# A change to a kernel

A Trainium2 kernel in Tile for eight cores. Each change is traced through the code before it is run; then its result is given, and at the end why.

## The inputs

From the reference program:

~~~python
kernel_name = 'mk_adj_preln_d1_adj_r2_b00a43'
_drawn_inputs = setup_float32
def setup_float32(seed: int=0):
    np.random.seed(seed)
    _w = jnp.asarray
    def _rec_inputs():
        import jax
        import jax.numpy as jnp
        _gk = jax.random.key(0)
        x = 0.0001732 + 1 * jax.random.normal(jax.random.fold_in(_gk, 1), (5120, 64), jnp.float32)
        _a = jax.random.bernoulli(jax.random.fold_in(_gk, 2), 0.00078125, (5120, 5120))
        _af = _a.astype(jnp.float32)
        _af = _af * jax.random.uniform(jax.random.fold_in(_gk, 3), (5120, 5120), jnp.float32, 0.05, 0.02)
        adj = _af
        return (x, adj)
    x, adj = _rec_inputs()
    def _L0_gnn_setup():
        import jax, jax.numpy as jnp
        import numpy as np
        N_USERS = 2048
        N_ITEMS = 3072
        EMB = 64
        LN_EPS = 1e-05
        key = jax.random.key(0)
        ks = jax.random.split(key, 10)
        N = N_USERS + N_ITEMS
        ego = jax.random.normal(ks[0], (N, EMB), jnp.float32)
        adj = (jax.random.uniform(ks[1], (N, N), jnp.float32) < 0.01).astype(jnp.float32) * 0.02
        xav = float(np.sqrt(6.0 / (EMB + EMB)))
        W_u = jax.random.uniform(ks[2], (EMB, EMB), jnp.float32, -xav, xav)
        W_i = jax.random.uniform(ks[3], (EMB, EMB), jnp.float32, -xav, xav)
        diag_u = jax.random.uniform(ks[4], (N_USERS,), jnp.float32, 0.99, 1.01)
        diag_i = jax.random.uniform(ks[5], (N_ITEMS,), jnp.float32, 0.99, 1.01)
        par_u = jax.random.uniform(ks[6], (2,), jnp.float32, 0.0, 0.99)
        par_i = jax.random.uniform(ks[7], (2,), jnp.float32, 0.0, 0.99)
        ln_gamma = jnp.ones((EMB,), jnp.float32)
        ln_beta = jnp.zeros((EMB,), jnp.float32)
        return {'ego_embeddings': ego, 'adj': adj, 'W_u': W_u, 'diag_u': diag_u, 'par_u': par_u, 'W_i': W_i, 'diag_i': diag_i, 'par_i': par_i, 'ln_gamma': ln_gamma, 'ln_beta': ln_beta}
    _L0_gnn_all = _L0_gnn_setup()
    _L0_gnn_in = {k: v for k, v in _L0_gnn_all.items() if k in ('W_u', 'diag_u', 'par_u', 'W_i', 'diag_i', 'par_i', 'ln_gamma', 'ln_beta')}
    del _L0_gnn_all
    return {'x': x, 'adj': adj, 'L0_gnn_W_u': _L0_gnn_in['W_u'], 'L0_gnn_diag_u': _L0_gnn_in['diag_u'], 'L0_gnn_par_u': _L0_gnn_in['par_u'], 'L0_gnn_W_i': _L0_gnn_in['W_i'], 'L0_gnn_diag_i': _L0_gnn_in['diag_i'], 'L0_gnn_par_i': _L0_gnn_in['par_i'], 'L0_gnn_ln_gamma': _L0_gnn_in['ln_gamma'], 'L0_gnn_ln_beta': _L0_gnn_in['ln_beta']}
def setup_float32(seed=0):
    import zlib
    import numpy as np
    out = dict(_drawn_inputs(seed))
    spreads = {'L0_gnn_ln_gamma': (1.0, 0.2), 'L0_gnn_ln_beta': (0.0, 0.1)}
    factors = {'L0_gnn_diag_u': 8.0, 'L0_gnn_W_i': 2.767, 'L0_gnn_diag_i': 8.0}
    for name, (base, spread) in spreads.items():
        noise = np.random.default_rng([zlib.crc32(name.encode()), seed]).standard_normal(out[name].shape)
        drawn = base * np.exp(spread * noise) if base else spread * noise
        out[name] = jnp.asarray(drawn.astype(out[name].dtype))
    for name, factor in factors.items():
        out[name] = (out[name] * factor).astype(out[name].dtype)
    return out
def setup_inputs():
    return {k: jnp.asarray(v).astype(jnp.bfloat16) for k, v in setup_float32(0).items()}
~~~

## The kernel

This version passes the check below.

~~~python
import ml_dtypes
import numpy as np
from concourse import bass, mybir
from concourse.kernels.custom_comms.operand import get_peer_info
from concourse.libnrt import ArmIdentity
BF = mybir.dt.bfloat16
F32 = mybir.dt.float32
ALU = mybir.AluOpType
ACTF = mybir.ActivationFunctionType
P = 128
E = 64
NU, N = 2048, 5120
KD = 32
KN = 8
NB = KD * P
EPS = 1e-5
CHUNKS = ((0, 384), (384, 256))
def input_shard_spec():
    return {"adj": (None, ("core_a", "core_b", "hbm"))}
def cent_const():
    c = np.kron(np.eye(2), np.eye(E) - 1.0 / E)
    return c.astype(ml_dtypes.bfloat16)
def kernel(tc, ins, outs):
    nc = tc.nc
    x, adj, out = ins["x"], ins["adj"], outs[0]
    cent_c = nc.inline_tensor(cent_const(), name="cent_c")
    xd = x[0:NB, :].rearrange("(h p n) f -> p h n f", h=2, n=KD // 2)
    xo_d = x[0:NB, :].rearrange("(h p m d) f -> m p d h f", h=2, m=2, d=8)
    xn = x[NB:N, :].rearrange("(p k) f -> p k f", k=KN)
    du, di = ins["L0_gnn_diag_u"], ins["L0_gnn_diag_i"]
    dud = du[:].rearrange("(p n) -> p n", n=KD // 2)
    did = di[0 : NB - NU].rearrange("(p n) -> p n", n=KD // 2)
    din = di[NB - NU : N - NU].rearrange("(p k) -> p k", k=KN)
    ad = adj[0:NB, :].rearrange("(h p n) w -> h p n w", h=2, n=KD // 2)
    an = adj[NB:N, :].rearrange("(p k) w -> p k w", k=KN)
    def after(ins, *prev):
        for p in prev:
            tc.add_manual_dep(
                ins.ins, p.ins.name,
                mybir.DependencyInfo(mybir.DependencyClass.Sync, mybir.DependencyReason.DATA), reason="load order")
    with tc.sbuf_pool(name="sb", bufs=1) as sb, \
         tc.psum_pool(name="ph", bufs=1) as ph, \
         tc.psum_pool(name="pt", bufs=1) as pt:
        e_mine = sb.tile([P, 5, E], BF, name="e_mine")
        e_all = sb.tile([P, 8, 5, E], BF, name="e_all")
        width = (2 * E, 2 * E, E)
        h_part = [sb.tile([P, 8, w], BF, name=f"h_part{i}") for i, w in enumerate(width + (2 * E,))]
        h_recv = [sb.tile([P, 8, w], BF, name=f"h_recv{i}") for i, w in enumerate(width + (2 * E,))]
        y_mine = [sb.tile([P, E], BF, name=f"y_mine{i}") for i in range(5)]
        y_all = [sb.tile([P, 8, E], BF, name=f"y_all{i}") for i in range(5)]
        with tc.collective(
            replica_groups=[list(range(8))],
            shared_outs=[e_all[:]] + [t[:] for t in h_recv + y_all],
            sems=15,
        ) as cc, tc.manual_schedule():
            s_e, s_h, s_y, s_l = cc.sems[0], cc.sems[1:5], cc.sems[5:10], cc.sems[10]
            s_u = ((cc.sems[11], cc.sems[12]), (cc.sems[13], cc.sems[14]))
            x5 = sb.tile([P, 5, E], BF, name="x5")
            a_sb = [sb.tile([P, KD + KN, w], BF, name=f"a{c}") for c, (c0, w) in enumerate(CHUNKS)]
            def load_adj(c, k, n):
                c0, w = CHUNKS[c]
                src = ad[k // 16, :, k % 16 : k % 16 + n, c0 : c0 + w] if k < KD else an[:, k - KD : k - KD + n, c0 : c0 + w]
                return nc.sync.dma_start(out=a_sb[c][:, k : k + n, :], in_=src)
            eps_t = sb.tile([P, 1], F32, name="eps_t")
            nc.vector.memset(eps_t[:], EPS)
            wbd = sb.tile([P, 2, P], BF, name="wbd")
            nc.vector.memset(wbd[:], 0.0)
            ident = sb.tile([P, P], BF, name="ident")
            ones = sb.tile([P, P], BF, name="ones")
            nc.vector.memset(ones[:], 1.0)
            cent = sb.tile([P, P], BF, name="cent")
            sel = sb.tile([P, 4, 4, 32], BF, name="sel")
            dall = sb.tile([P, KD + KN], BF, name="dall")
            par = sb.tile([P, 4], BF, name="par")
            gb = sb.tile([P, 2, E], BF, name="gb")
            wtmp = sb.tile([E, 2, E], BF, name="wtmp")
            pu, pi = ins["L0_gnn_par_u"], ins["L0_gnn_par_i"]
            warm = sb.tile([P, 1], F32, name="warm")
            load_adj(0, 32, 5)
            nc.sync.dma_start(out=wtmp[:, 0, :], in_=ins["L0_gnn_W_u"][:, :])
            pid_sp, pid_act, pid_dve = nc.sync.partition_id(), nc.scalar.partition_id(), nc.vector.partition_id()
            nc.scalar.dma_start(
                out=x5[:, 0:4, :].rearrange("p (h c) f -> p h c f", h=2), in_=xd[:, :, bass.ds(pid_act * 2, 2), :])
            nc.scalar.dma_start(out=x5[:, 4:5, :], in_=xn[:, bass.ds(pid_act, 1), :])
            nc.scalar.dma_start(out=dall[:, KD:], in_=din)
            nc.gpsimd.affine_select(
                out=ident[:], in_=ones[:], pattern=[[-1, P]], base=0, channel_multiplier=1,
                compare_op=ALU.is_equal, fill=0.0)
            nc.gpsimd.dma_start(out=par[:, 0:2], in_=pu[:].partition_broadcast(P))
            nc.gpsimd.dma_start(out=par[:, 2:4], in_=pi[:].partition_broadcast(P))
            nc.gpsimd.dma_start(out=dall[:, 0 : KD // 2], in_=dud)
            nc.gpsimd.dma_start(out=dall[:, KD // 2 : KD], in_=did)
            load_adj(0, 37, 3)
            nc.sync.dma_start(out=wtmp[:, 1, :], in_=ins["L0_gnn_W_i"][:, :])
            load_adj(0, 0, 4)
            nc.scalar.activation(warm[:], eps_t[:], ACTF.Sqrt, bias=eps_t[:])
            for k in (4, 8, 12):
                load_adj(0, k, 4)
            def row_stats(src, name, n=5):
                st = sb.tile([P, n, 6], F32, name=f"st_{name}")
                mv = sb.tile([P, n, 2], F32, name=f"mv_{name}")
                sd = sb.tile([P, n], F32, name=f"sd_{name}")
                for k in range(n):
                    nc.vector.bn_stats(st[:, k, :], src[:, k, :])
                for k in range(n):
                    nc.vector.bn_aggr(mv[:, k, :], st[:, k, :])
                nc.scalar.activation(sd[:], mv[:, :, 1], ACTF.Sqrt, bias=eps_t[:])
                return mv, sd
            cpar = sb.tile([P, 2], F32, name="cpar")
            dcr = sb.tile([P, 5], F32, name="dcr")
            hh = sb.tile([P, 5, E], BF, name="hh")
            nc.gpsimd.tensor_tensor(cpar[:], par[:, 0:4:2], par[:, 1:4:2], ALU.mult)
            def scale_w(g):
                for u in range(2):
                    us = slice(E * u, E * u + E)
                    nc.gpsimd.tensor_scalar(wbd[us, g, us], wtmp[:, g, :], cpar[0:E, g : g + 1], None, ALU.mult)
            for g in range(2):
                scale_w(g)
            mv, sd = row_stats(x5, "x")
            rx = sb.tile([P, 5, E], BF, name="rx")
            for k in range(5):
                nc.vector.tensor_scalar(rx[:, k, :], x5[:, k, :], mv[:, k, 0:1], 0.0, ALU.subtract, ALU.max)
            htp = pt.tile([P, 3, P], BF, name="htp", tag="T0")
            rxf = rx[:].rearrange("p k f -> p (k f)")
            nc.tensor.transpose(htp[:, 0, :], rxf[:, 0:128], ident[:])
            nc.tensor.transpose(htp[:, 1, :], rxf[:, 128:256], ident[:])
            nc.tensor.transpose(htp[0:E, 2, :], rxf[:, 256:320], ident[:])
            ht = sb.tile([P, 3, P], BF, name="ht")
            nc.vector.tensor_copy(ht[:, 0:2, :], htp[:, 0:2, :])
            nc.vector.tensor_copy(ht[0:E, 2, :], htp[0:E, 2, :])
            rs = sb.tile([P, 5], F32, name="rs_x")
            nc.vector.reciprocal(rs[:], sd[:])
            nc.vector.tensor_tensor(
                dcr[:, 0:4].rearrange("p (m c) -> p m c", m=2),
                dall[:, 0:KD].rearrange("p (m k) -> p m k", m=2)[:, :, bass.ds(pid_dve * 2, 2)],
                rs[:, 0:4].rearrange("p (m c) -> p m c", m=2), ALU.mult)
            nc.vector.tensor_tensor(dcr[:, 4:5], dall[:, bass.ds(pid_dve + KD, 1)], rs[:, 4:5], ALU.mult)
            nc.vector.tensor_tensor(hh[:], rx[:], rs[:].unsqueeze(2).to_broadcast([P, 5, E]), ALU.mult)
            hw = pt.tile([P, 5, E], F32, name="hw", tag="T1")
            hwf = hw[:].rearrange("p k f -> p (k f)")
            for j in range(2):
                nc.tensor.matmul(hwf[:, j * 128 : j * 128 + 128], ht[:, j, :], wbd[:, j, :], start=True, stop=True)
            nc.tensor.matmul(hw[:, 4, :], ht[0:E, 2, :], wbd[0:E, 1, 0:E], start=True, stop=True)
            hwd = sb.tile([P, 5, E], F32, name="hwd")
            nc.vector.tensor_tensor(hwd[:], hw[:], dcr[:].unsqueeze(2).to_broadcast([P, 5, E]), ALU.mult)
            e_done = nc.vector.tensor_tensor(e_mine[:], hwd[:], hh[:], ALU.add)
            inc_e = cc.remote_dma_broadcast_einops(
                e_all[:], e_mine[:], remote_sem=s_e, repeat="R p k f -> S p R k f")
            gate = [e_done]
            rest = [(0, k, 4) for k in range(16, KD - 4, 4)] + [(0, KD - 4, 2), (0, KD - 2, 1), (0, KD - 1, 1)]
            rest += [(1, k, 4) for k in (32, 36)] + [(1, k, 4) for k in range(0, KD - 4, 4)]
            rest += [(1, KD - 4, 2), (1, KD - 2, 1), (1, KD - 1, 1)]
            for c, k, n in rest:
                after(load_adj(c, k, n), *gate)
                gate = []
            xo = sb.tile([P, 4, E], BF, name="xo")
            for m in range(2):
                nc.sync.dma_start(out=xo[:, 2 * m : 2 * m + 2, :], in_=xo_d[m, :, bass.ds(pid_sp, 1), :, :])
            for v in range(4):
                cols = ident[:, 64 * (v // 2) + v % 2 : 64 * (v // 2) + 64 : 2]
                nc.gpsimd.tensor_copy(sel[:, v, :, :], cols.unsqueeze(1).to_broadcast([P, 4, 32]))
            cc.wait_inc(s_e, inc_e, acquire=[e_all[:]])
            base = sb.tile([P, 5, E], F32, name="base")
            nc.gpsimd.tensor_tensor(base[:, 4, :], x5[:, 4, :], hh[:, 4, :], ALU.add)
            hT = [ph.tile([P, 512], F32, name=f"hT{q}") for q in range(4)]
            hN = ph.tile([P, KN, E], F32, name="hN")
            NC = len(CHUNKS)
            NG = [w // P for _, w in CHUNKS]
            atn = [sb.tile([P, ng, KN, P], BF, name=f"atn{c}") for c, ng in enumerate(NG)]
            at = [sb.tile([P, 2, 2 * ng, KD // 2, 32], F32, name=f"at{c}") for c, ng in enumerate(NG)]
            t_sb = [sb.tile([P, ng, E], BF, name=f"t{c}") for c, ng in enumerate(NG)]
            trep = [sb.tile([P, 4 * ng, E], BF, name=f"trep{c}") for c, ng in enumerate(NG)]
            mov = [t[:].rearrange("p h b n i -> p h b (n i)").bitcast(BF).rearrange("p h b (m r) -> p h b r m", r=2)
                   for t in at]
            def pe_transposes(c, g, tag):
                tp = pt.tile([P, KN, P], BF, name="tp", tag=tag)
                for d in range(KN):
                    nc.tensor.transpose(tp[:, d, :], a_sb[c][:, KD + d, g * P : g * P + P], ident[:])
                nc.scalar.copy(atn[c][:, g, :, :].bitcast(F32), tp[:].bitcast(F32))
            def dve_transposes(c):
                a32 = a_sb[c][:].rearrange("p k w -> p (k w)").bitcast(F32).rearrange(
                    "p (k b j) -> p k b j", b=2 * NG[c], j=32)
                for k in range(0, KD, 2):
                    n = k % 16
                    nc.vector.transpose(
                        at[c][:, k // 16, :, n : n + 2, :], a32[:, k : k + 2, :, :].rearrange("p n b j -> p b n j"))
            def stage1(c, tags):
                t_ps = [pt.tile([P, E], F32, name=f"t_ps{g}", tag=tags[g]) for g in range(NG[c])]
                order = list(range(KD, KD + KN)) + list(range(KD))
                def step(k, g):
                    ek = e_all[:, k % 16 // 2, k // 16 * 2 + k % 2, :] if k < KD else e_all[:, k - KD, 4, :]
                    nc.tensor.matmul(t_ps[g][:], a_sb[c][:, k, g * P : g * P + P], ek,
                                     start=(k == order[0]), stop=(k == order[-1]))
                for k in order[:-1]:
                    for g in range(NG[c]):
                        step(k, g)
                for g in range(NG[c]):
                    for k in order[-1:]:
                        step(k, g)
                    nc.scalar.copy(t_sb[c][:, g, :], t_ps[g][:])
            def replicate(c, g, *tags):
                n = 4 // len(tags)
                for v0, tag in zip(range(0, 4, n), tags):
                    trep_ps = pt.tile([P, n, E], F32, name="trep_ps", tag=tag)
                    for v in range(n):
                        nc.tensor.matmul(trep_ps[:, v, :], sel[:, v0 + v, :, :], t_sb[c][:, g, :],
                                         start=(v == 0), stop=True, skip_group_check=True)
                    nc.scalar.copy(trep[c][:, g * 4 + v0 : g * 4 + v0 + n, :], trep_ps[:])
            def nat_rows(c, g):
                for d in range(KN):
                    nc.tensor.matmul(
                        hN[:, d, :], atn[c][:, g, d, :], t_sb[c][:, g, :],
                        start=(c == 0 and g == 0 and d == 0), stop=(c == NC - 1 and g == NG[c] - 1),
                        skip_group_check=True)
            def dve_rows(c, dst, cols, start, stop):
                for s in range(4 * NG[c]):
                    b, r = (s // 4) * 2 + (s % 4) // 2, s % 2
                    for h in range(2):
                        for q in range(4):
                            ps = slice(32 * q, 32 * q + 32)
                            nc.tensor.matmul(
                                dst[q][64 * h : 64 * h + 64], trep[c][ps, s, :], mov[c][ps, h, b, r, cols],
                                start=(start and s == 0), stop=(stop and s == 4 * NG[c] - 1), skip_group_check=True)
            def all_to_all(i):
                return cc.remote_dma_broadcast_einops(
                    h_recv[i][:], h_part[i][:], remote_sem=s_h[i], rearrange="R p S f -> S p R f")
            def all_to_all_m(m):
                def send(sem, *at):
                    return cc.remote_dma_broadcast_einops(
                        h_recv[m][at], h_part[m][at], remote_sem=sem, local_sem=s_l if m else None,
                        rearrange="R p S f -> S p R f")
                every = slice(None)
                return [send(s_h[m], every, every, slice(0, E))] + [
                    send(s_u[m][u], slice(E * u, E * u + E), every, slice(E, 2 * E)) for u in range(2)]
            def evacuate(i, q, src, eng, ds=slice(0, 8)):
                (nc.vector.tensor_copy if eng == "v" else nc.scalar.copy)(
                    h_part[i][:, ds, 32 * q : 32 * q + 32], src.rearrange("p (d i) -> p d i", d=8)[:, ds, :])
            inc_h = [None] * 4
            for g, tag in enumerate(("T2", "T0", "T1")):
                pe_transposes(0, g, tag)
            dve_transposes(0)
            stage1(0, ("T2", "T0", "T1"))
            dve_transposes(1)
            for g, tag in enumerate(("T2", "T0", "T1")):
                replicate(0, g, tag)
            nat_rows(0, 0)
            dve_rows(0, [t[:, :] for t in hT], slice(0, 512), True, False)
            pe_transposes(1, 0, "T0")
            for q in range(4):
                evacuate(3, q, hT[q][:, 256:512], "s")
            inc_h[3] = all_to_all(3)
            nc.gpsimd.dma_start(out=gb[:, 0, :], in_=ins["L0_gnn_ln_gamma"][:].partition_broadcast(P))
            nc.gpsimd.dma_start(out=gb[:, 1, :], in_=ins["L0_gnn_ln_beta"][:].partition_broadcast(P))
            nc.gpsimd.dma_start(out=cent[:], in_=cent_c[:, :])
            pe_transposes(1, 1, "T1")
            nat_rows(0, 1)
            stage1(1, ("T2", "T0"))
            nat_rows(0, 2)
            replicate(1, 0, "T2", "T1")
            replicate(1, 1, "T0")
            nat_rows(1, 0)
            nat_rows(1, 1)
            mvo, sdo = row_stats(xo, "xo", 4)
            rxo = sb.tile([P, 4, E], F32, name="rxo")
            rso = sb.tile([P, 4], F32, name="rso")
            for k in range(4):
                nc.vector.tensor_scalar(rxo[:, k, :], xo[:, k, :], mvo[:, k, 0:1], 0.0, ALU.subtract, ALU.max)
            nc.vector.reciprocal(rso[:], sdo[:])
            for k in range(4):
                nc.vector.scalar_tensor_tensor(
                    base[:, k, :], rxo[:, k, :], rso[:, k : k + 1], xo[:, k, :], ALU.mult, ALU.add)
            nc.scalar.copy(h_part[2][:], hN[:])
            inc_h[2] = all_to_all(2)
            nc.gpsimd.tensor_tensor(base[:], base[:], gb[:, 1:2, :].to_broadcast([P, 5, E]), ALU.add)
            dve_rows(1, [t[:, 0:256] for t in hT], slice(0, 256), False, True)
            for q in range(4):
                evacuate(0, q, hT[q][:, 0:256], "vs"[q % 2])
            inc_h[0] = all_to_all_m(0)
            hU = [pt.tile([P, 256], F32, name="hU0", tag="T1"), pt.tile([P, 256], F32, name="hU1", tag="T2"),
                  pt.tile([P, 256], F32, name="hU2", tag="T0"), ph.tile([P, 256], F32, name="hU3", tag="hN")]
            dve_rows(1, [t[:, :] for t in hU], slice(256, 512), True, True)
            hsn = ph.tile([P, E], F32, name="hsn", tag="hT1")
            cc.wait_inc(s_h[2], inc_h[2], acquire=[h_recv[2][:]])
            for r in range(8):
                nc.tensor.matmul(hsn[:], ident[:], h_recv[2][:, r, :], start=(r == 0), stop=(r == 7))
            stn = sb.tile([P, 6], F32, name="stn")
            mvn = sb.tile([P, 2], F32, name="mvn")
            for q, eng in enumerate("vsss"):
                evacuate(1, q, hU[q][:], eng)
            nc.vector.bn_stats(stn[:], hsn[:])
            inc_h[1] = all_to_all_m(1)
            hs = [[ph.tile([P, E], F32, name="hs00", tag="hT2"), pt.tile([P, E], F32, name="hs01", tag="T2")],
                  [ph.tile([P, E], F32, name="hs10", tag="hT3"), pt.tile([P, E], F32, name="hs11", tag="T1")]]
            cc.wait_inc(s_h[3], inc_h[3], acquire=[h_recv[3][:]])
            for u in range(2):
                for r in range(8):
                    nc.tensor.matmul(hs[1][u][:], h_recv[3][:, r, :], cent[:, E * u : E * u + E], start=(r == 0), stop=False)
            cc.wait_inc(s_h[0], inc_h[0][0], acquire=[h_recv[0][:, :, 0:E]])
            for u in range(2):
                ps = slice(E * u, E * u + E)
                cc.wait_inc(s_u[0][u], inc_h[0][1 + u], acquire=[h_recv[0][ps, :, E : 2 * E]])
                for r in range(8):
                    nc.tensor.matmul(hs[0][u][:], h_recv[0][ps, r, :], cent[ps, ps], start=(r == 0), stop=(r == 7))
            cc.wait_inc(s_h[1], inc_h[1][0], acquire=[h_recv[1][:, :, 0:E]])
            for u in range(2):
                ps = slice(E * u, E * u + E)
                cc.wait_inc(s_u[1][u], inc_h[1][1 + u], acquire=[h_recv[1][ps, :, E : 2 * E]])
                for r in range(8):
                    nc.tensor.matmul(hs[1][u][:], h_recv[1][ps, r, :], cent[ps, ps], start=False, stop=(r == 7))
            sd2 = [sb.tile([P, n], F32, name=f"sd2_{i}") for i, n in enumerate((2, 2, 1))]
            rs2 = [sb.tile([P, n], F32, name=f"rs2_{i}") for i, n in enumerate((2, 2, 1))]
            hg = [sb.tile([P, n, E], F32, name=f"hg{i}") for i, n in enumerate((2, 2, 1))]
            om = out[0:NB, :].rearrange("(h p m d) f -> m h p d f", h=2, m=2, d=8)
            on = out[NB:N, :].rearrange("(p d) f -> p d f", d=8)
            def finish(i, u):
                k = 2 * i + u
                y = nc.vector.scalar_tensor_tensor(
                    y_mine[k][:], hg[i][:, u, :], rs2[i][:, u : u + 1], base[:, k, :], ALU.mult, ALU.add)
                return y
            nc.vector.bn_aggr(mvn[:], stn[:])
            nc.scalar.activation(sd2[2][:], mvn[:, 1:2], ACTF.Sqrt, bias=eps_t[:])
            nc.vector.scalar_tensor_tensor(hg[2][:, 0, :], hsn[:], mvn[:, 0:1], gb[:, 0, :], ALU.subtract, ALU.mult)
            nc.vector.reciprocal(rs2[2][:], sd2[2][:])
            var = sb.tile([P, 4], F32, name="var")
            def deviation(m, u):
                k = 2 * m + u
                sq = sb.tile([P, E], F32, name=f"sq{k}")
                nc.scalar.activation(sq[:], hs[m][u][:], ACTF.Square, scale=E ** -0.5, accum_out=var[:, k : k + 1])
                nc.scalar.activation(sd2[m][:, u : u + 1], var[:, k : k + 1], ACTF.Sqrt, bias=eps_t[:])
            def by_gamma(m, u):
                nc.vector.tensor_tensor(hg[m][:, u, :], hs[m][u][:], gb[:, 0, :], ALU.mult)
            def inverse(m, u):
                nc.vector.reciprocal(rs2[m][:, u : u + 1], sd2[m][:, u : u + 1])
            for m in range(2):
                for u in range(2):
                    deviation(m, u)
            finish(2, 0)
            by_gamma(0, 0)
            inverse(0, 0)
            finish(0, 0)
            inverse(0, 1)
            by_gamma(0, 1)
            by_gamma(1, 0)
            finish(0, 1)
            inverse(1, 0)
            by_gamma(1, 1)
            finish(1, 0)
            inverse(1, 1)
            finish(1, 1)
            stores = ((4, on), (0, om[0, 0]), (1, om[0, 1]), (2, om[1, 0]), (3, om[1, 1]))
            pas = {a.logical: a.pa for a in (ArmIdentity(k, n=128) for k in range(128))}
            for arm in tc.SwitchCoreId([mybir.EngineType.Pool, mybir.EngineType.SP], n=128):
                rank = arm.logical % 8
                chip = [get_peer_info(pas[arm.logical - rank + q], pas[arm.logical - rank]) for q in range(8)]
                engines = [bin(c.peer_dma_mask).count("1") for c in chip]
                to = chip[rank]
                for k, _ in stores:
                    cc.remote_dma(
                        y_all[k][:, rank, :], y_mine[k][:], remote_sem=s_y[k], local_sem=s_l,
                        pid=to.peer_pid, routing_id=to.peer_routing_id, dma_engine_mask=to.peer_dma_mask)
                cc.wait_inc(s_l, 3 * 16 + 5 * engines[rank], acquire_for_writing=[h_part[1][:]] + [t[:] for t in y_mine])
                if rank == 0:
                    for k, dst in stores:
                        cc.wait_inc(s_y[k], sum(engines), acquire=[y_all[k][:]])
                        nc.sync.dma_start(out=dst, in_=y_all[k][:])
~~~

## The check

Each version is built for the chip and then run in the instruction-level simulator with its race detector on. The run must end, and the outputs must be finite and agree with the reference within bounds. A version can fail by a data race, a semaphore race, a deadlock, NaN or inf, wrong values, a read of memory that it has not written, or a refusal by the build. The simulator fills memory that was never written with NaN and refuses most reads of bytes that still belong to an earlier tile. Tile gives a tile its slot at its first write; tiles of one tag take their slots in the order in which the code first writes them, while other ready work may be reordered; a deadlock over slots is found when the kernel is built.

## Change 1, to the kernel above

~~~diff
--- before.py
+++ after.py
@@ -51,10 +51,11 @@
         with tc.collective(
             replica_groups=[list(range(8))],
             shared_outs=[e_all[:]] + [t[:] for t in h_recv + y_all],
-            sems=15,
+            sems=8,
         ) as cc, tc.manual_schedule():
-            s_e, s_h, s_y, s_l = cc.sems[0], cc.sems[1:5], cc.sems[5:10], cc.sems[10]
-            s_u = ((cc.sems[11], cc.sems[12]), (cc.sems[13], cc.sems[14]))
+            s_e, s_n, s_3, s_l = cc.sems[0:4]
+            s_u = (cc.sems[4:6], cc.sems[6:8])
+            s_y = (s_n, s_3, s_u[0][0], s_u[0][1], s_e)
             x5 = sb.tile([P, 5, E], BF, name="x5")
             a_sb = [sb.tile([P, KD + KN, w], BF, name=f"a{c}") for c, (c0, w) in enumerate(CHUNKS)]
             def load_adj(c, k, n):
@@ -145,7 +146,7 @@
             nc.vector.tensor_tensor(hwd[:], hw[:], dcr[:].unsqueeze(2).to_broadcast([P, 5, E]), ALU.mult)
             e_done = nc.vector.tensor_tensor(e_mine[:], hwd[:], hh[:], ALU.add)
             inc_e = cc.remote_dma_broadcast_einops(
-                e_all[:], e_mine[:], remote_sem=s_e, repeat="R p k f -> S p R k f")
+                e_all[:], e_mine[:], remote_sem=s_e, local_sem=s_l, repeat="R p k f -> S p R k f")
             gate = [e_done]
             rest = [(0, k, 4) for k in range(16, KD - 4, 4)] + [(0, KD - 4, 2), (0, KD - 2, 1), (0, KD - 1, 1)]
             rest += [(1, k, 4) for k in (32, 36)] + [(1, k, 4) for k in range(0, KD - 4, 4)]
@@ -223,14 +224,14 @@
                                 start=(start and s == 0), stop=(stop and s == 4 * NG[c] - 1), skip_group_check=True)
             def all_to_all(i):
                 return cc.remote_dma_broadcast_einops(
-                    h_recv[i][:], h_part[i][:], remote_sem=s_h[i], rearrange="R p S f -> S p R f")
+                    h_recv[i][:], h_part[i][:], remote_sem=s_n if i == 2 else s_3, local_sem=s_l, rearrange="R p S f -> S p R f")
             def all_to_all_m(m):
                 def send(sem, *at):
                     return cc.remote_dma_broadcast_einops(
-                        h_recv[m][at], h_part[m][at], remote_sem=sem, local_sem=s_l if m else None,
+                        h_recv[m][at], h_part[m][at], remote_sem=sem, local_sem=s_l,
                         rearrange="R p S f -> S p R f")
                 every = slice(None)
-                return [send(s_h[m], every, every, slice(0, E))] + [
+                return [send(s_u[m][0], every, every, slice(0, E))] + [
                     send(s_u[m][u], slice(E * u, E * u + E), every, slice(E, 2 * E)) for u in range(2)]
             def evacuate(i, q, src, eng, ds=slice(0, 8)):
                 (nc.vector.tensor_copy if eng == "v" else nc.scalar.copy)(
@@ -280,7 +281,7 @@
                   pt.tile([P, 256], F32, name="hU2", tag="T0"), ph.tile([P, 256], F32, name="hU3", tag="hN")]
             dve_rows(1, [t[:, :] for t in hU], slice(256, 512), True, True)
             hsn = ph.tile([P, E], F32, name="hsn", tag="hT1")
-            cc.wait_inc(s_h[2], inc_h[2], acquire=[h_recv[2][:]])
+            cc.wait_inc(s_n, inc_h[2], acquire=[h_recv[2][:]])
             for r in range(8):
                 nc.tensor.matmul(hsn[:], ident[:], h_recv[2][:, r, :], start=(r == 0), stop=(r == 7))
             stn = sb.tile([P, 6], F32, name="stn")
@@ -291,20 +292,28 @@
             inc_h[1] = all_to_all_m(1)
             hs = [[ph.tile([P, E], F32, name="hs00", tag="hT2"), pt.tile([P, E], F32, name="hs01", tag="T2")],
                   [ph.tile([P, E], F32, name="hs10", tag="hT3"), pt.tile([P, E], F32, name="hs11", tag="T1")]]
-            cc.wait_inc(s_h[3], inc_h[3], acquire=[h_recv[3][:]])
+            cc.wait_inc(s_3, inc_h[3], acquire=[h_recv[3][:]])
             for u in range(2):
                 for r in range(8):
                     nc.tensor.matmul(hs[1][u][:], h_recv[3][:, r, :], cent[:, E * u : E * u + E], start=(r == 0), stop=False)
-            cc.wait_inc(s_h[0], inc_h[0][0], acquire=[h_recv[0][:, :, 0:E]])
             for u in range(2):
                 ps = slice(E * u, E * u + E)
-                cc.wait_inc(s_u[0][u], inc_h[0][1 + u], acquire=[h_recv[0][ps, :, E : 2 * E]])
+                if u:
+                    cc.wait_inc(s_u[0][1], inc_h[0][2], acquire=[h_recv[0][ps, :, E : 2 * E]])
+                else:
+                    cc.wait_inc(
+                        s_u[0][0], inc_h[0][0] + inc_h[0][1],
+                        acquire=[h_recv[0][:, :, 0:E], h_recv[0][ps, :, E : 2 * E]])
                 for r in range(8):
                     nc.tensor.matmul(hs[0][u][:], h_recv[0][ps, r, :], cent[ps, ps], start=(r == 0), stop=(r == 7))
-            cc.wait_inc(s_h[1], inc_h[1][0], acquire=[h_recv[1][:, :, 0:E]])
             for u in range(2):
                 ps = slice(E * u, E * u + E)
-                cc.wait_inc(s_u[1][u], inc_h[1][1 + u], acquire=[h_recv[1][ps, :, E : 2 * E]])
+                if u:
+                    cc.wait_inc(s_u[1][1], inc_h[1][2], acquire=[h_recv[1][ps, :, E : 2 * E]])
+                else:
+                    cc.wait_inc(
+                        s_u[1][0], inc_h[1][0] + inc_h[1][1],
+                        acquire=[h_recv[1][:, :, 0:E], h_recv[1][ps, :, E : 2 * E]])
                 for r in range(8):
                     nc.tensor.matmul(hs[1][u][:], h_recv[1][ps, r, :], cent[ps, ps], start=False, stop=(r == 7))
             sd2 = [sb.tile([P, n], F32, name=f"sd2_{i}") for i, n in enumerate((2, 2, 1))]
@@ -358,7 +367,8 @@
                     cc.remote_dma(
                         y_all[k][:, rank, :], y_mine[k][:], remote_sem=s_y[k], local_sem=s_l,
                         pid=to.peer_pid, routing_id=to.peer_routing_id, dma_engine_mask=to.peer_dma_mask)
-                cc.wait_inc(s_l, 3 * 16 + 5 * engines[rank], acquire_for_writing=[h_part[1][:]] + [t[:] for t in y_mine])
+                cc.wait_inc(
+                    s_l, 9 * 16 + 5 * engines[rank], acquire_for_writing=[t[:] for t in [e_mine] + h_part + y_mine])
                 if rank == 0:
                     for k, dst in stores:
                         cc.wait_inc(s_y[k], sum(engines), acquire=[y_all[k][:]])
~~~

### Trace

1. The diff, hunk by hunk.
   - Sems: 15 become 8. `s_e, s_n, s_3, s_l` are indices 0 to 3, `s_u` is 4:6 and 6:8, and `s_y` is now an alias tuple `(s_n, s_3, s_u[0][0], s_u[0][1], s_e)`.
   - The e broadcast gains `local_sem=s_l`.
   - `all_to_all(i)` uses `s_n` for i=2 and `s_3` for i=3, and gains `local_sem=s_l`.
   - `all_to_all_m(m)` always uses `s_l`; its first piece moves from `s_h[m]` to `s_u[m][0]`.
   - The waits are renamed; for u=0 the two former waits become one on `inc[0] + inc[1]` with two acquire regions.
   - The final `s_l` wait asks for `9 * 16 + 5 * engines[rank]` and releases `e_mine`, all `h_part` and all `y_mine`.
   - No PSUM bank, pool tag or tile shape changes.

2. Names and indices. `cc.sems[0:4]` unpacks into four names, and `s_u` takes 4, 5 and 6, 7, so indices 0 to 7 are all used and none is out of range. Is any use of `s_h` left? `all_to_all`, `all_to_all_m` and the waits on h_recv 2, 3, 0 and 1 are all rewritten, and no printed line still names `s_h`. `[e_mine] + h_part + y_mine` joins three lists of tiles. No undefined name is left.

3. Does the local count agree with the sends? Sends with `local_sem=s_l`: e is 1, `all_to_all(3)` is 1, `all_to_all(2)` is 1, `all_to_all_m(0)` is 3 and `all_to_all_m(1)` is 3, total 9. The former version had 3 such sends, all from m=1, and asked for 3*16, so one broadcast adds 16. 9*16 = 144, and five y sends add `5 * engines[rank]`. The wait equals the whole total, so it cannot pass before every send has read its source. The count holds.

4. The merged u=0 wait. For m=0, `s_u[0][0]` receives piece 0 (columns 0:64, all partitions) and piece 1 (partitions 0:64, columns 64:128). Waiting for `inc_h[0][0] + inc_h[0][1]` asks for both from all senders, and both regions are acquired. The u=0 matmul reads `h_recv[0][0:64, r, :]`, which is covered. The u=1 matmul reads partitions 64:128: columns 0:64 came with piece 0, columns 64:128 with `s_u[0][1]`. The same holds for m=1 on `s_u[1]`. Taken alone, these two increments are both required by the wait, so their order does not matter.

5. Now the aliases. On rank 0 each y arrival increments a semaphore that an earlier wait on rank 0 used: y0 on `s_n`, y1 on `s_3`, y2 on `s_u[0][0]`, y3 on `s_u[0][1]`, y4 on `s_e`. For each, the question is whether rank 0's earlier wait is finished before another rank r can send the y.

6. y4 on `s_e`. Rank r's y4 comes from `finish(2, 0)`, which rests on `hsn`, the sum of `h_recv[2][:, r, :]` over eight senders, rank 0 among them. Rank 0's `h_part[2]` comes from `hN`, which comes from `t_sb`, which comes from `stage1`, which reads `e_all` after `cc.wait_inc(s_e, inc_e, ...)`. So rank 0's wait on `s_e` precedes its h_part[2] send, which precedes rank r's y4. This alias is ordered by data.

7. y0 on `s_n`. Rank r's y0 needs `hs[0][0]`, hence `h_recv[0]` from rank 0, and by PE order also h_recv[2] and h_recv[3]. What did rank 0 do before it sent those? In program order: `inc_h[3] = all_to_all(3)`, `inc_h[2] = all_to_all(2)`, `inc_h[0] = all_to_all_m(0)`, and only then `cc.wait_inc(s_n, inc_h[2], ...)`. Its `h_part[0]` is evacuated from `hT`, which reads nothing from h_recv. So nothing rank r needs for y0 lies behind rank 0's wait on `s_n`.
   Does y0 wait for m=1? `finish(0, 0)` reads `hg[0]`, `rs2[0][:, 0:1]` and `base`; ACT does `deviation(0, 0)` first. It does not.

8. A concrete schedule for `s_n`. Rank 7's `h_part[2]` has landed on rank 3 but its copy to rank 0 is late. Rank 3 has all of h_recv 2, 3 and 0 for itself, finishes y4 and y0, and sends y0 with `remote_sem=s_y[0]`, which is `s_n` on rank 0. Rank 0's wait for the total of eight senders can then be helped over its threshold by rank 3's increments while rank 7's block is still missing. The Trainium skill's page on DMA warns of exactly this: when two DMAs in flight share one semaphore, the early completions of the later one can fill the count of the earlier. It also says that nothing orders DMAs across engines, so rank 7's arrival on rank 3 says nothing about its arrival on rank 0.

9. y2 on `s_u[0][0]`. Rank r's y2 needs `hs[1][0]`, hence rank 0's `h_part[1]`. Rank 0 issues `inc_h[1] = all_to_all_m(1)` before `cc.wait_inc(s_3, ...)` and before the wait on `s_u[0][0]`. h_part[1] comes from `hU`, that is from `trep` and `mov`, not from h_recv. So the order fails again, and for y3 on `s_u[0][1]` by the same path. For y1 on `s_3`, rank r needs rank 0's h_part 2, 3 and 0, and by DVE order 1, all sent before rank 0 waits on `s_3`. Four of five aliases are unordered.

10. Could something else hold the y sends back? They sit in `SwitchCoreId` on Pool and SP at the end of each rank's own program; that orders rank r's own steps, while the waits in question are on rank 0. No printed line is a barrier among the cores, and no message from rank 0 follows its `s_n`, `s_3` or `s_u[0]` waits except its own y. How `wait_inc` accounts internally for a reused semaphore is not printed; whether it counts up or resets, an early y increment still lands on a wait that is not ordered with it.

11. Could it fail sooner otherwise? The builder has fewer semaphores to place and the same tiles. A deadlock would need a missing increment: for every wait on rank 0 the required sums arrive, and other ranks receive no y. In a simulation whose cores run nearly in step, the values could well be right, since the first waits are usually met before any y is made; so wrong values are not the first sign.

12. Forecast: the local count, the merged waits and the y4 alias are sound. The aliases of y0, y1, y2 and y3 put increments of a later message on semaphores whose earlier wait on rank 0 has no order with the sender. That is there on every schedule as a missing order, and the race detector should report it as a semaphore race, with `s_n`, `s_3` or `s_u[0]` as the place.

Verdict before the run: it fails with a semaphore race (chance of passing: 18 in 100).

### Result

The version failed with a semaphore race.

~~~text
concourse.bass_interp.WorkerRaceCondition: Worker process crashed during simulation: 1 (exit code 1)
Worker 1 raised bass_rust.SemaphoreRace: PE (I-2576) waits for semaphore $102 collective_1_88 >= 16, which can be met by core 0 (I-749) (incremented it to 2), core 5 (I-749) (incremented it to 4), core 4 (I-749) (incremented it to 6), core 1 (I-749) (incremented it to 8), core 7 (I-749) (incremented it to 10), core 6 (I-749) (incremented it to 12), core 2 (I-749) (incremented it to 14), core 3 (I-749) (incremented it to 16) and also by core 2 (I-1054) (incremented it to 96): on hardware the wait may pass after either.
~~~

## Trying a fix

Steps 7 to 9 found it. PE I-2576 waits for 16, eight I-749 increments of 2; core 2's I-1054 reaches 96, likely a y arrival. All y need a semaphore without earlier waits; one, awaited at its full total, suffices.

~~~diff
--- before.py
+++ after.py
@@ -52,9 +52,9 @@
             replica_groups=[list(range(8))],
             shared_outs=[e_all[:]] + [t[:] for t in h_recv + y_all],
-            sems=8,
+            sems=9,
         ) as cc, tc.manual_schedule():
             s_e, s_n, s_3, s_l = cc.sems[0:4]
             s_u = (cc.sems[4:6], cc.sems[6:8])
-            s_y = (s_n, s_3, s_u[0][0], s_u[0][1], s_e)
+            s_y = cc.sems[8]
             x5 = sb.tile([P, 5, E], BF, name="x5")
             a_sb = [sb.tile([P, KD + KN, w], BF, name=f"a{c}") for c, (c0, w) in enumerate(CHUNKS)]
@@ -366,10 +366,10 @@
                 for k, _ in stores:
                     cc.remote_dma(
-                        y_all[k][:, rank, :], y_mine[k][:], remote_sem=s_y[k], local_sem=s_l,
+                        y_all[k][:, rank, :], y_mine[k][:], remote_sem=s_y, local_sem=s_l,
                         pid=to.peer_pid, routing_id=to.peer_routing_id, dma_engine_mask=to.peer_dma_mask)
                 cc.wait_inc(
                     s_l, 9 * 16 + 5 * engines[rank], acquire_for_writing=[t[:] for t in [e_mine] + h_part + y_mine])
                 if rank == 0:
+                    cc.wait_inc(s_y, 5 * sum(engines), acquire=[t[:] for t in y_all])
                     for k, dst in stores:
-                        cc.wait_inc(s_y[k], sum(engines), acquire=[y_all[k][:]])
                         nc.sync.dma_start(out=dst, in_=y_all[k][:])
~~~

No y increment touches a semaphore of an earlier message. All five y messages share one slot, but its only wait asks for their whole total, so no partial count can release a store. Nine semaphores remain instead of fifteen, with the merged waits and the local count kept. The new risk is the larger count, or a fault in the nine local sends that the race hid; both look small. Chance of passing: 88 in 100.

The patched version passed the check.

The patch cures the fault: the run confirms one fresh `s_y` awaited at `5 * sum(engines)`, and was not on a chip. "All y need" is too wide: y4 on `s_e` was ordered, as step 6 shows, so the patch also drops a sound alias. It gives up the separate waits: each of the five stores now waits for all y messages. Nine semaphores remain; the nine local sends and merged waits passed only together.

## Why change 1 failed

The deciding rule, settled for these tools, is that a remote increment that the wait does not count is reported if nothing orders whether it lands before or after the wait, nor orders it after all the increments that the wait counts. Here `cc.wait_inc` itself holds nothing; the core's later reads and writes of the acquired buffers wait. Core 0's sends that y0, y1, y2 and y3 need stand ahead of the aliased waits and read nothing from `h_recv`, so a peer can finish such a y before core 0's PE has passed its wait. Before the change `s_y` was `cc.sems[5:10]`, apart from `s_h` and `s_u`.

On a chip, in the order the message shows, all eight pushes have landed before 96, so only the checker objects; a push that trails a y was not run.

The trace in hindsight. One sentence of step 10 is false: that no message from rank 0 follows its `s_n` wait except its own y. `inc_h[1] = all_to_all_m(1)` stands after `cc.wait_inc(s_n, inc_h[2], ...)` in the code. The forecast does not suffer, since that send reads nothing from `h_recv` and y0 does not need it. Step 7 decided it, and step 9 carries the same path to y1, y2 and y3. Step 3 recounts to 1+1+1+3+3 = 9 sends, 144.

Step 8's late block from rank 7 was not run, and the message records the opposite order. Step 10 left the accounting of `wait_inc` open. The call itself executes nothing, and the message shows that the slot counts on, from 16 up to 96. The patched version drops step 6's alias on `s_e` together with the four unordered ones.

To carry over. When a change reuses a remote semaphore for a later message, check for each alias that the later sender depends on data the receiver could send only after the reads guarded by its earlier wait; a send issued before those reads gives no such order. An alias is also safe if the later increment is ordered after all the increments that the earlier wait counts; here a y follows the pushes that its sender received, not those that core 0 received.
